# A change to a kernel

A Trainium2 kernel in raw Bass. Each change is traced through the code before it is run; then its result is given, and at the end why.

## The inputs

From the reference program:

~~~python
kernel_name = 'mk_xattn_ffn_d2_seqx_r4_0a30f8'
~~~

The reference program's inputs, by name, type and shape:

~~~text
x: float32 [16, 112, 256]
ctx_1024: float32 [16, 375, 256]
mask_BxS_bk1: bool [16, 112]
L0_xattn_Wq: float32 [256, 1024]
L0_xattn_Wk: float32 [256, 1024]
L0_xattn_Wv: float32 [256, 1024]
L0_xattn_Wo: float32 [1024, 256]
L0_xattn_bo: float32 [256]
L0_ffn_gate_w: float32 [2, 256]
L0_ffn_w1: float32 [2, 256, 1024]
L0_ffn_b1: float32 [2, 1024]
L0_ffn_w2: float32 [2, 1024, 256]
L0_ffn_b2: float32 [2, 256]
L0_ffn_sw1: float32 [256, 1024]
L0_ffn_sb1: float32 [1024]
L0_ffn_sw2: float32 [1024, 256]
L0_ffn_sb2: float32 [256]
L1_ffn_weight_int8: int8 [256, 256]
L1_ffn_weight_scale: float32 [256, 1]
L1_ffn_bias: float32 [256]
~~~

## The kernel

This version passes the check below. Parts that the changes do not touch are left out, as marked.

~~~python
from contextlib import ExitStack
import concourse.bass as bass
from concourse import mybir
F32 = mybir.dt.float32
F32R = mybir.dt.float32r
BF16 = mybir.dt.bfloat16
I8 = mybir.dt.int8
U8 = mybir.dt.uint8
I32 = mybir.dt.int32
ALU = mybir.AluOpType
ACT = mybir.ActivationFunctionType
AX = mybir.AxisListType
P = 128
LN_EPS = 1e-5
# ... lines 15 to 19 left out
NORM_OPS = 13
# ... lines 21 to 25 left out
def build_program(nc, x, ctx_t, ctx_n, row_mask, wq, wk, wv, wo, bo, gate, ffn_up, ffn_b1, ffn_down, ffn_b2,
                  w_int8, w_scale, q_bias, out):
    S, B, D = x.shape
# ... lines 29 to 43 left out
    GB = 4
# ... lines 45 to 61 left out
    def is_slot(s):
        return 0 <= s < NS and SEGMENTS[s][0] == "slot"
    with ExitStack() as ctx:
        def sb(name, shape, dt=F32, stack=ctx):
            return stack.enter_context(nc.sbuf_tensor(name, shape, dt))
        def sem(name):
            return ctx.enter_context(nc.semaphore(name))
        bank = [ctx.enter_context(nc.psum_tensor(f"bank{i}", [P, 512], F32)) for i in range(8)]
        bank_b = [bank[6 + i][:, :].bitcast(BF16) for i in range(2)]
        heads_bank = [bank[6], bank[7]]
        x_all = sb("x_all", [S, B, D])
        ident = sb("ident", [P, P])
        ident_b = sb("ident_b", [P, P], BF16)
        bo_row = sb("bo_row", [S, D])
        xn_t = sb("xn_t", [P, KT, B, S])
        class Norm:
            def __init__(self, name, n):
                self.stats = sb(f"{name}_stats", [S, n, 6])
                self.moments = sb(f"{name}_moments", [S, n, 2])
                self.var = sb(f"{name}_var", [S, n])
                self.half = sb(f"{name}_half", [S, n])
                self.bits = sb(f"{name}_bits", [S, n], I32)
                self.rstd = self.bits[:, :].bitcast(F32)
                self.term = sb(f"{name}_term", [S, n])
                self.step = sem(f"{name}_step")
        norm1, norm2, norm3, norm4 = Norm("norm1", B), Norm("norm2", 2), Norm("norm3", GB), Norm("norm4", B)
        b1_col = sb("b1_col", [P, 3, MT])
        b2_part = sb("b2_part", [P, 3, KT])
        b2_col = sb("b2_col", [P, KT])
        gate_in = sb("gate_in", [P, KT, 2])
        gate_diff = sb("gate_diff", [P, KT])
        gate_row = sb("gate_row", [S, D])
        gate_work = sb("gate_work", [P, D])
        gate_rep = gate_work[:, 0:KT * S].rearrange("p (k s) -> p k s", k=KT)
        gate_sum = sb("gate_sum", [S, 2])
        upto = sb("upto", [S, S], BF16)
        ones_b = sb("ones_b", [S, P], BF16)
        ones = sb("ones", [P, 2])
        chosen = sb("chosen", [S, 2], BF16)
        chosen_sum = sb("chosen_sum", [S, 2], BF16)
        token = sb("token", [S, B])
        from_end = sb("from_end", [S, B])
        rank = sb("rank", [S, 2])
        offset = sb("offset", [S, 2])
        place = sb("place", [S, B], I32)
        place_now = sb("place_now", [S, 1], I32)
        mask_words = sb("mask_words", [S, B // 4], I32)
        mask_u8 = mask_words[:, :].bitcast(U8)
        mask_bias = sb("mask_bias", [S, B])
        neg_max = sb("neg_max", [S, HH])
        row_sum = sb("row_sum", [S, HH])
# ... lines 113 to 118 stand in the diff
        out_scale = sb("out_scale", [P, KT])
        abs_row = sb("abs_row", [P, 1])
        abs_all = sb("abs_all", [P, 1])
        x_scale_rcp = sb("x_scale_rcp", [P, 1])
        x_scale = sb("x_scale", [P, 1])
        with ExitStack() as shared:
            wo_hi, wo_lo = (sb(f"wo_{n}", [P, H // 2, D], F32R, shared) for n in ("hi", "lo"))
        stage = [sb(f"stage{i}", [P, 2048]) for i in range(2)]
        up_hi, up_lo, down_hi, down_lo = {}, {}, {}, {}
        def ffn_weights(e, stack):
            up_hi[e] = sb(f"up_hi{e}", [P, KT, HID], F32R, stack)
            up_lo[e] = sb(f"up_lo{e}", [P, KT, HID], F32R, stack)
            down_hi[e] = sb(f"down_hi{e}", [P, MT, D], F32R, stack)
            down_lo[e] = sb(f"down_lo{e}", [P, MT, D], F32R, stack)
        ffn_weights(SHARED_W, ctx)
        with ExitStack() as attn:
            wq_hi, wq_lo = up_hi[SHARED_W], up_lo[SHARED_W]
            wk_hi, wk_lo = (t[SHARED_W][:, :, :].rearrange("p m d -> p (m d)").rearrange("p (k n) -> p k n", k=KT)
                            for t in (down_hi, down_lo))
            wq_sb = sb("wq_sb", [P, KT, INNER], F32, attn)
            xq_hi, xq_lo = (sb(f"xq_{n}", [P, KT, 2 * S], F32R, attn) for n in ("hi", "lo"))
            wv_hi, wv_lo = (sb(f"wv_{n}", [P, KT, INNER], F32R, attn) for n in ("hi", "lo"))
            ctx_raw = sb("ctx_raw", [P, KT, CP], F32, attn)
            ctx_hi, ctx_lo = ([sb(f"ctx_{n}{i}", [P, KT, CP], F32R, attn) for i in range(2)] for n in ("hi", "lo"))
            k_parts, q_parts = [None, None], [None, None]
            k_parts[0] = sb("k_parts0", [P, 2, PAIRS, CP], F32R, attn)
            q_parts[0] = sb("q_parts0", [P, 2, PAIRS, 2 * S], F32R, attn)
            wo_sb = sb("wo_sb", [P, H // 2, D], F32, attn)
            k_parts[1] = sb("k_parts1", [P, 2, PAIRS, CP], F32R, attn)
            q_parts[1] = sb("q_parts1", [P, 2, PAIRS, 2 * S], F32R, attn)
            v_sb = [sb(f"v{c}", [CJ, JT, 512], F32, attn) for c in range(2)]
            probs = [sb(f"probs{i}", [S, C], F32, attn) for i in range(HH)]
            probs_t = [sb(f"probs_t{i}", [CJ, JT, S], F32, attn) for i in range(QUAD)]
            with ExitStack() as shared:
                heads_t = sb("heads_t", [P, PAIRS, S], F32, shared)
            heads_hi = sb("heads_hi", [P, PAIRS, S], F32R, attn)
        with ExitStack() as ffn:
            xs_hi, xs_lo = ([sb(f"xs_{n}{e}", [P, KT, GT], F32R, ffn) for e in range(2)] for n in ("hi", "lo"))
            ffn_weights(FIRST_W, ffn)
            ffn_weights(SECOND_W, ffn)
            hid = [sb(f"hid{i}", [P, GT], F32, ffn) for i in range(2)]
            hid_hi, hid_lo = ([sb(f"hid_{n}{i}", [P, GT], F32R, ffn) for i in range(3)] for n in ("hi", "lo"))
            y_t = sb("y_t", [P, KT, GT], F32, ffn)
            xn_more = sb("xn_more", [S, 2 * D], F32, ffn)
            xn += [xn_more[:, i * D:(i + 1) * D] for i in range(2)]
            rows_in = [sb(f"rows_in{i}", [S, GB, D], F32, ffn) for i in range(2)]
            y_rows = [sb(f"y_rows{i}", [S, 2 * D], F32, ffn) for i in range(2)]
            idle_hid = sb("idle_hid", [P, 2, MT], F32, ffn)
            idle_pair = sb("idle_pair", [P, 2, MT, 2], F32R, ffn)
            idle_row = sb("idle_row", [2, 2 * D], F32, ffn)
            b2_both = sb("b2_both", [P, KT], F32, ffn)
# ... lines 170 to 172 left out
            which = sb("which", [P, CHOSEN], I32, ffn)
# ... lines 174 to 214 left out
        weights_hi = sem("weights_hi")
        weights_split = sem("weights_split")
        ctx_loaded = sem("ctx_loaded")
        ctx_rounded = sem("ctx_rounded")
        ctx_split = sem("ctx_split")
        consts = sem("consts")
        pool_step = sem("pool_step")
        xn_ready = [sem(f"xn_ready{i}") for i in range(3)]
        xn_turned = [sem(f"xn_turned{i}") for i in range(3)]
        xn_t_ready = [sem(f"xn_t_ready{i}") for i in range(3)]
        bo_added = sem("bo_added")
        proj_ready = [sem(f"proj_ready{i}") for i in range(2)]
        proj_used = [sem(f"proj_used{i}") for i in range(2)]
        hi_ready = sem("hi_ready")
        scores_ready = sem("scores_ready")
        max_ready = sem("max_ready")
        exp_ready = sem("exp_ready")
        rcp_ready = sem("rcp_ready")
        probs_ready = sem("probs_ready")
        turned_ready = sem("turned_ready")
        probs_t_ready = [sem(f"probs_t_ready{i}") for i in range(2)]
        heads_ready = sem("heads_ready")
        heads_t_ready = sem("heads_t_ready")
        heads_split = sem("heads_split")
        wo_rounded = sem("wo_rounded")
        wo_split = sem("wo_split")
        wo_ready = sem("wo_ready")
        x_added = sem("x_added")
        gate_step = sem("gate_step")
        gate_turned = sem("gate_turned")
        gate_row_ready = sem("gate_row_ready")
        lists_ready = sem("lists_ready")
        blank_ready = sem("blank_ready")
        blanked = sem("blanked")
        gate_summed = sem("gate_summed")
        chosen_ready = sem("chosen_ready")
        counted = sem("counted")
        rank_ready = sem("rank_ready")
        place_ready = sem("place_ready")
        sum_ready = sem("sum_ready")
        scattered = sem("scattered")
        total_ready = sem("total_ready")
        which_step = sem("which_step")
        which_ready = sem("which_ready")
        idle_step = sem("idle_step")
        idle_ready = sem("idle_ready")
        b2_ready = sem("b2_ready")
        rows_loaded = [sem(f"rows_loaded{i}") for i in range(2)]
        rows_turned = sem("rows_turned")
        rows_hi = sem("rows_hi")
        y_rows_ready = sem("y_rows_ready")
        stored = [sem(f"stored{i}") for i in range(2)]
# ... lines 267 to 272 stand in the diff
        up_ready = sem("up_ready")
        relu_ready = sem("relu_ready")
        hid_rounded = sem("hid_rounded")
        hid_ready = sem("hid_ready")
        down_ready = sem("down_ready")
        y_ready = sem("y_ready")
        y_turned = sem("y_turned")
        y_added = sem("y_added")
        ring_n_loaded = [sem(f"ring_n_loaded{i}") for i in range(9)]
        ring_t_loaded = [sem(f"ring_t_loaded{i}") for i in range(9)]
        energy_ready = sem("energy_ready")
        masked_ready = sem("masked_ready")
        neg_ready = sem("neg_ready")
        p2_ready = sem("p2_ready")
        p2_turned = sem("p2_turned")
        p2_t_ready = sem("p2_t_ready")
        rcp2_ready = sem("rcp2_ready")
        mix_ready = sem("mix_ready")
        x2_added = sem("x2_added")
        scale_step = sem("scale_step")
        all_max = sem("all_max")
        out_scale_ready = sem("out_scale_ready")
        extreme_step = sem("extreme_step")
        mask_ready = sem("mask_ready")
        ratio_ready = sem("ratio_ready")
        clip_ready = sem("clip_ready")
        own_ratio_ready = sem("own_ratio_ready")
        clipped = sem("clipped")
        xi_turned = sem("xi_turned")
        xi_t_ready = sem("xi_t_ready")
        acc_ready = sem("acc_ready")
        abs_zeroed = sem("abs_zeroed")
        ident_b_ready = sem("ident_b_ready")
        out_t_ready = sem("out_t_ready")
        out_turned = sem("out_turned")
        result_ready = sem("result_ready")
        out_stored = sem("out_stored")
        block = ctx.enter_context(nc.Block())
        PAIR_UNIT, Q_UNIT, K_UNIT, V_UNIT = -1, 0, 1, 5
        COUNT_COL = D
        Y_OUT = 1
        def turn_y_stage(s):
            if s + 1 == FIRST_SLOT or s == NS - 1:
                return 4
            return 3 if s == NS - 2 else 6
        def turn_rows_stage(s):
            return 6 if s + 1 == FIRST_SLOT else 3
        def down_banks(s):
            return (bank[3], bank[4]) if s % 2 == 0 else (bank[5], bank[6])
        MISC_BANK, IDLE_BANK = bank[7], bank[6]
        def energy_bank(t):
            return bank[t % 2]
# ... lines 325 to 339 left out
        class Units:
# ... lines 341 to 359 left out
            def first(self, which):
                return next(k for step in self.steps() for k in step if k % 2 == which)
# ... lines 362 to 384 left out
        for c in range(2):
            for src, hi, lo in ((wk, wk_hi, wk_lo), (wv, wv_hi, wv_lo)):
                half = slice(512 * c, 512 * c + 512)
# ... lines 388 to 432 left out
        def _(eng):
# ... lines 434 to 438 left out
            def load_wq(c):
                half = slice(512 * c, 512 * c + 512)
# ... lines 441 to 507 left out
                r = t % NR
                if t >= NR:
                    eng.wait_ge(energy_ready, t - NR + 1)
                eng.dma_start(ring_t[r][:, :, 0:C], ctx_t[t]).then_inc(ring_t_loaded[r], 16)
                if t >= NR:
                    eng.wait_ge(mix_ready, t - NR + 1)
                eng.dma_start(ring_n[r], ctx_n[t].rearrange("(j p) d -> p j d", j=JT)).then_inc(ring_n_loaded[r], 16)
            eng.wait_ge(scattered, 16 * B)
            load_rows(0)
            load_piece(EXPERT_PIECE + 3)
            load_rows(1)
            eng.wait_ge(which_ready, 1)
            experts = [eng.value_load(which[0:1, i:i + 1], min_val=1, max_val=2) for i in range(CHOSEN)]
            load_chosen(0, experts[0])
            load_rows(2)
            load_rows(3)
            store_rows(0)
            load_chosen(1, experts[1])
            load_rows(4)
            store_rows(1)
            load_chosen(2, experts[2])
            store_rows(2)
            eng.wait_ge(weights_split, len(PIECES))
            load_ring(0)
            load_ring(1)
            eng.wait_ge(down_ready, FIRST_SLOT + SLOTS - 1)
            store_rows(3)
            load_ring(2)
            eng.wait_ge(down_ready, FIRST_SLOT + SLOTS)
            store_rows(4)
            for t in range(3, 2 + len(ring_late)):
                load_ring(t)
            eng.wait_ge(y_merged, 2)
            for t in range(2 + len(ring_late), B):
                load_ring(t)
            for i in range(NG):
                for j in range(2):
                    eng.wait_ge(result_ready, 2 * i + j + 1)
                    b = GB * i + 2 * j
                    eng.dma_start(out[:, b:b + 2, :], result[i][:, 2 * D * j:2 * D * j + 2 * D]
                                  .rearrange("s (g d) -> s g d", g=2)).then_inc(out_stored, 16)
            eng.wait_ge(out_stored, 16 * 2 * NG)
        @block.gpsimd
        def _(eng):
            eng.memset(ctx_raw[:, :, C:CP], 0.0).then_inc(consts, 1)
            eng.memset(ident[:, :], 0.0).then_inc(pool_step, 1)
            eng.wait_ge(pool_step, 1)
            eng.affine_select(out=ident[:, :], in_=ident[:, :], compare_op=ALU.not_equal, fill=1.0, base=0,
                              pattern=[[-1, P]], channel_multiplier=1).then_inc(consts, 1)
            eng.memset(ident_b[:, :], 0.0).then_inc(pool_step, 1)
            eng.wait_ge(pool_step, 2)
            eng.affine_select(out=ident_b[:, :], in_=ident_b[:, :], compare_op=ALU.not_equal, fill=1.0, base=0,
# ... lines 560 to 565 stand in the diff
            eng.memset(chosen_sum[:, :], 0.0).then_inc(lists_ready, 1)
            eng.iota(place[:, :], pattern=[[S, B]], base=0, channel_multiplier=1).then_inc(pool_step, 1)
            eng.wait_ge(pool_step, 5)
            eng.affine_select(out=upto[:, :], in_=upto[:, :], compare_op=ALU.is_ge, fill=0.0, base=0,
                              pattern=[[1, S]], channel_multiplier=-1).then_inc(lists_ready, 1)
            eng.tensor_copy(token[:, :], place[:, :]).then_inc(pool_step, 1)
            eng.wait_ge(pool_step, 6)
            eng.tensor_scalar(from_end[:, :], token[:, :], -1.0, float(ROWS), ALU.mult, ALU.add).then_inc(lists_ready, 1)
            def add_bo(b):
                eng.wait_ge(xn_ready[0], b + 1)
                eng.tensor_tensor(x_all[:, b, :], x_all[:, b, :], bo_row[:, :], ALU.add).then_inc(bo_added, 1)
            def batch(b, last=False):
                for c, u in ((0, 2 * b), (1, 2 * b + 1)):
                    for s in range(HH):
                        g = HH * u + s
                        if s == 4 and c == 1 and not last:
                            add_bo(b + 1)
                        scattering = s == 4 and c == 1 and not (isinstance(b, int) and b < 2)
                        if scattering:
                            eng.wait_ge(place_ready, b - 1)
                        eng.wait_ge(rcp_ready, g + 1)
                        eng.tensor_tensor(probs[s][:, :], probs[s][:, :], row_rcp[:, s:s + 1].broadcast_to([S, C]),
                                          ALU.mult).then_inc(probs_ready, 1)
                        if scattering:
                            scatter(b - 2, xn[1])
            def scatter(b, rows):
                to = place[:, b:b + 1] if isinstance(b, int) else place_now[:, :]
                eng.indirect_dma_start(routed, bass.IndirectOffsetOnAxis(to, 0), rows, None).then_inc(scattered, 16)
            eng.wait_ge(bo_loaded, 16)
            add_bo(0)
            batch(0)
            eng.wait_ge(blanked, 16)
            batch(1)
            with eng.Fori(2, B - 1) as b:
                batch(b)
            batch(B - 1, last=True)
            eng.wait_ge(place_ready, B - 1)
            scatter(B - 2, xn[1])
            scatter(B - 1, xn[0])
            def gather(g):
                if g >= 2:
                    eng.wait_ge(y_merged, g - 1)
                for j in range(GB):
                    b = GB * g + j
                    eng.indirect_dma_start(y_back[g % 2][:, j, :], None, answers,
                                           bass.IndirectOffsetOnAxis(place[:, b:b + 1], 0)) \
                       .then_inc(gathered[g % 2], 16)
            for h in range(2):
                eng.wait_ge(stored[h], 16 * SLOTS)
            for g in range(NG):
                gather(g)
# ... lines 617 to 623 left out
        def _(eng):
# ... lines 625 to 664 left out
            def exponential(visit, v, i):
                r = QUAD * v + i
                eng.wait_ge(max_ready, QUAD * visit + i + 1)
                eng.activation(probs[r][:, :], SCORE_BANKS[i][0:S, 0:C], ACT.Exp,
                               bias=neg_max[:, r:r + 1], accum_out=row_sum[:, r:r + 1]).then_inc(exp_ready, 1)
# ... lines 670 to 743 left out
            def normalise_group(g):
# ... lines 745 to 747 left out
                for j in range(GB):
                    eng.activation(xn[j], x_all[:, GB * g + j, :], ACT.Identity, scale=norm3.rstd[:, j:j + 1],
                                   bias=shift3[:, j:j + 1]).then_inc(xn_ready[2], 1)
# ... lines 751 to 760 left out
            def y_out(s):
# ... lines 762 to 766 left out
                for k in range(KT):
                    eng.activation(y_t[:, k, :], down_banks(s)[k][:, 0:GT], ACT.Identity, bias=output_bias(s, k)) \
# ... lines 769 to 781 left out
            def relu(s, m):
# ... lines 783 to 786 left out
                if is_slot(s) and s - FIRST_SLOT == 2 and m == 0:
                    eng.wait_ge(which_ready, 2)
                bias = hidden_bias(s, m)
                o = eng.activation(hid[n % 2][:, :], bank[n % 3][:, 0:GT], ACT.Relu, bias=bias)
                if not is_slot(s):
                    o = eng.activation(hid_hi[n % 3][:, :], bank[n % 3][:, 0:GT], ACT.Relu, bias=bias)
                o.then_inc(relu_ready, 1)
            eng.wait_ge(mask_ready, 1)
            for s in range(NS):
                for m in range(MT):
                    relu(s, m)
                    if (s, m) in SPLIT_AT:
                        i, h = SPLIT_AT[s, m]
                        if i >= CHOSEN_PIECE:
                            eng.wait_ge(down_ready, s)
                        piece_hi(i, h)
                    if s == 0 and m == 6:
                        for j in range(2):
                            tokens_out(1, B - 2 + j, bank[6][:, KT * S * j:KT * S * (j + 1)])
                    if s >= 1 and m == Y_OUT:
                        y_out(s - 1)
                    if m == turn_y_stage(s) + 1 and is_slot(s - 1):
                        y_rows_out(s - 1)
                    if m == turn_rows_stage(s) + 1 and is_slot(s + 1):
                        rows_out(s + 1)
                    if s == NS - 1 and m == 5:
                        normalise_group(0)
            group_out(0)
            y_out(NS - 1)
            def masked(t):
                eng.wait_ge(energy_ready, t + 1)
                if t >= 2:
                    eng.wait_ge(p2_turned, t - 1)
                eng.activation(energy[t % 2], energy_bank(t)[0:S, 0:C], ACT.Identity,
                               scale=XSCALE, bias=mask_bias[:, t:t + 1]).then_inc(masked_ready, 1)
            def soft(t):
                j = t % HH
                eng.wait_ge(neg_ready, t + 1)
                eng.activation(attn_p[t % 2], energy[t % 2], ACT.Exp, bias=neg_max[:, j:j + 1],
                               accum_out=row_sum[:, j:j + 1]).then_inc(p2_ready, 1)
            def attn_out(t):
                eng.wait_ge(p2_turned, t + 1)
                eng.activation(attn_t[t % 2][:, :, :], turned_bank(t)[0:CJ, 0:JT * S]
                               .rearrange("p (j s) -> p j s", j=JT), ACT.Copy).then_inc(p2_t_ready, 1)
            for t in range(B):
                masked(t)
                if t >= 1:
                    attn_out(t - 1)
                soft(t)
                if t % GB == 1 and t // GB + 1 < NG:
                    normalise_group(t // GB + 1)
# ... lines 838 to 843 stand in the diff
                for j in range(VECTOR_RATIOS[i], GB):
                    b = GB * i + j
                    o = eng.activation(ratio[i % 2][:, j * D:(j + 1) * D], x_all[:, b, :], ACT.Identity,
                                       scale=ratio_scale[:, b:b + 1], bias=ratio_shift[:, b:b + 1])
                o.then_inc(ratio_ready, 1)
            def xi_out(i):
                eng.wait_ge(xi_turned, i + 1)
                if i >= 2:
                    eng.wait_ge(acc_ready, KT * (i - 1))
                eng.activation(xi_t[i % 2][:, :, :], bank_b[i % 2][:, 0:KT * GT]
                               .rearrange("p (k t) -> p k t", k=KT), ACT.Copy).then_inc(xi_t_ready, 1)
            def answers_out(i):
                for part in (slice(0, GT),) if i < NG - 1 else (slice(0, 2 * S), slice(2 * S, GT)):
                    for k in range(KT):
                        eng.wait_ge(acc_ready, KT * i + k + 1)
                        eng.activation(out_t[i][:, k, part], bank[2 * (i % 2) + k][:, part], ACT.Identity,
                                       scale=out_scale[:, k:k + 1], bias=qb_col[:, k:k + 1]).then_inc(out_t_ready, 1)
            eng.wait_ge(scale_step, 7)
            ratios(0)
            ratios(1)
            ratios(2)
            xi_out(0)
            xi_out(1)
            eng.wait_ge(out_scale_ready, 1)
            eng.wait_ge(late_loaded, 16 * 3)
            answers_out(0)
            xi_out(2)
            answers_out(1)
            xi_out(NG - 1)
            answers_out(NG - 2)
            answers_out(NG - 1)
        @block.vector
        def _(eng):
            def piece_lo(i, h=None):
                _, hi, lo, place = PIECES[i]
                if i < FFN_PIECE:
                    eng.wait_ge(weights_hi, i + 1)
                    eng.tensor_tensor(lo, place, hi.bitcast(F32), ALU.subtract).then_inc(weights_split, 1)
                else:
                    for k in range(2) if h is None else (h,):
                        eng.wait_ge(weights_hi, hi_halves(i) + k + 1)
                        o = eng.tensor_tensor(piece_half(lo, k), piece_half(place, k), piece_half(hi, k).bitcast(F32),
                                              ALU.subtract)
                        if k == 1:
                            o.then_inc(weights_split, 1)
                        elif i == FFN_PIECE + 1:
                            o.then_inc(down_half, 1)
            def ctx_rest(b, e):
                eng.wait_ge(ctx_rounded, b + 1)
                eng.tensor_tensor(ctx_lo[e][:, :, :], ctx_raw[:, :, :], ctx_hi[e][:, :, :].bitcast(F32), ALU.subtract) \
                   .then_inc(ctx_split, 1)
            def norm_stats(norm, j, b):
                eng.bn_stats(norm.stats[:, j, :], x_all[:, b, :]).then_inc(norm.step, 1)
            def norm_moments(norm, j):
                eng.bn_aggr(norm.moments[:, j, :], norm.stats[:, j, :]).then_inc(norm.step, 1)
            def norm_op(norm, base, i, cols):
                var, half, term, bits, rstd = (t[:, cols] for t in (norm.var, norm.half, norm.term, norm.bits,
                                                                    norm.rstd))
                if i != 1:
                    eng.wait_ge(norm.step, base + i)
                if i == 0:
                    o = eng.tensor_scalar(var, norm.moments[:, cols, 1], LN_EPS, None, ALU.add)
                elif i == 1:
                    o = eng.tensor_scalar(half, norm.moments[:, cols, 1], LN_EPS, -0.5, ALU.add, ALU.mult)
                elif i == 2:
                    o = eng.tensor_scalar(bits, var.bitcast(I32), 1, None, ALU.arith_shift_right)
                elif i == 3:
                    o = eng.tensor_scalar(bits, bits, -1.0, RSQRT_MAGIC, ALU.mult, ALU.add)
                elif cols == slice(0, 1):
                    if i % 3 == 1:
                        o = eng.tensor_scalar(term, rstd, rstd, None, ALU.mult)
                    elif i % 3 == 2:
                        o = eng.tensor_scalar(term, term, half, None, ALU.mult)
                    else:
                        o = eng.tensor_scalar(rstd, term, 1.5, rstd, ALU.add, ALU.mult)
                elif i % 3 == 1:
                    o = eng.tensor_tensor(term, rstd, rstd, ALU.mult)
                elif i % 3 == 2:
                    o = eng.tensor_tensor(term, term, half, ALU.mult)
                else:
                    o = eng.scalar_tensor_tensor(out=rstd, in0=term, scalar=1.5, in1=rstd, op0=ALU.add, op1=ALU.mult)
                o.then_inc(norm.step, 1)
            def norm_batches(norm, base, first, n):
                for b in range(first, first + n):
                    norm_stats(norm, b, b)
                eng.wait_ge(norm.step, base + n)
                for b in range(first, first + n):
                    norm_moments(norm, b)
                for i in range(NORM_OPS):
                    norm_op(norm, base + 2 * n, i, slice(first, first + n))
                eng.wait_ge(norm.step, base + 2 * n + NORM_OPS)
# ... lines 935 to 952 left out
            def normalise(which, norm, b, j, dest):
                return eng.tensor_scalar(dest, x_all[:, b, :], norm.moments[:, j, 0:1],
                                         norm.rstd[:, bass.ds(j, 1)], ALU.subtract, ALU.mult) \
# ... lines 956 to 961 left out
            def pair_rest(t, e):
                eng.wait_ge(xn_t_ready[0], t + 1)
                cols = slice(e * S, (e + 1) * S)
                eng.tensor_tensor(xq_lo[:, :, cols], TOKENS_BANK[:, 0:KT * S].rearrange("p (k s) -> p k s", k=KT),
                                  xq_hi[:, :, cols].bitcast(F32), ALU.subtract).then_inc(xq_split, 1)
            def unit_lo(f, k, cf, odd):
                eng.wait_ge(hi_ready, f.hi_count(k))
                if k <= Q_UNIT:
                    ps, dest = queries(f, k, odd)
                    eng.scalar_tensor_tensor(out=dest(q_parts[cf], 1), in0=ps, scalar=SCALE,
                                             in1=dest(q_parts[cf], 0).bitcast(F32), op0=ALU.mult, op1=ALU.subtract) \
                       .then_inc(proj_used[k % 2], 1)
                else:
                    eng.tensor_tensor(k_parts[cf][:, 1, k - K_UNIT, :], bank[k % 2][:, 0:CP],
                                      k_parts[cf][:, 0, k - K_UNIT, :].bitcast(F32), ALU.subtract) \
# ... lines 977 to 983 left out
            def pair_rcp(visit, v, i):
                r = QUAD * v + i
                eng.wait_ge(exp_ready, QUAD * visit + i + 2)
                eng.reciprocal(row_rcp[:, r:r + 2], row_sum[:, r:r + 2]).then_inc(rcp_ready, 2)
# ... lines 988 to 991 left out
            def heads_rest(u):
                eng.wait_ge(heads_t_ready, u + 1)
                eng.tensor_tensor(heads_lo[:, :, :],
                                  HEADS_BANK[:, 0:PAIRS * S].rearrange("p (a s) -> p a s", a=PAIRS),
                                  heads_hi[:, :, :].bitcast(F32), ALU.subtract).then_inc(heads_split, 1)
# ... lines 997 to 1000 left out
            def split_shared(s):
# ... lines 1002 to 1005 left out
                eng.tensor_tensor(xs_lo[s % 2][:, :, :], src, xs_hi[s % 2][:, :, :].bitcast(F32), ALU.subtract) \
                   .then_inc(xs_ready, 1)
            def batch(pair, odd, first=False, last=False):
# ... lines 1009 to 1011 left out
                for c, u, project, bf, units, later_units in halves(pair, odd, last):
                    steps = later_units.steps()
                    for v in range(2):
# ... lines 1015 to 1030 left out
                        if c == 1 and v == 0 and not first and not last:
                            norm_stats(norm2, 0, b - 1)
                            eng.wait_ge(norm2.step, (2 + NORM_OPS) * (b - 1) + 1)
# ... lines 1034 to 1042 left out
                        elif half:
                            raw, hi, lo, rounded, split = attention_weights(half[0])
                            eng.wait_ge(rounded, half[1] + 1)
                            eng.tensor_tensor(piece_half(lo, half[1]), piece_half(raw, half[1]),
                                              piece_half(hi, half[1]).bitcast(F32), ALU.subtract).then_inc(split, 1)
# ... lines 1048 to 1065 left out
                        if c == 1 and not first and not last:
                            norm2_steps(b - 1, 7 * v + 4, min(7 * v + 7, NORM_OPS))
                        if c == 1 and v == 1 and not first and not last:
                            eng.wait_ge(norm2.step, (2 + NORM_OPS) * (b - 1) + 2 + NORM_OPS)
# ... lines 1070 to 1074 left out
                        if c == 0 and v == 0 and second_batch:
                            eng.wait_ge(small_loaded, 16 * SMALL_LOADS)
                            eng.tensor_tensor(gate_diff[:, :], gate_in[:, :, 1], gate_in[:, :, 0], ALU.subtract) \
# ... lines 1078 to 1094 left out
            def norm2_steps(b, start, stop):
                for i in range(start, stop):
                    norm_op(norm2, (2 + NORM_OPS) * b + 2, i, slice(0, 1))
            def norm1_steps(n):
                base, rest = 2 * GB + 2 * NORM_OPS, B - GB
# ... lines 1100 to 1104 left out
                if n == 7:
                    eng.wait_ge(norm1.step, base + rest)
                    for b in range(GB, B):
                        norm_moments(norm1, b)
                if 8 <= n <= 12:
                    for i in range(3 * (n - 8), min(3 * (n - 8) + 3, NORM_OPS)):
                        norm_op(norm1, base + 2 * rest, i, slice(GB, B))
                if n == 13:
                    eng.wait_ge(norm1.step, base + 2 * rest + NORM_OPS)
            norm_batches(norm1, 2 + NORM_OPS, 1, GB - 1)
# ... lines 1115 to 1129 left out
            eng.tensor_scalar(mask_bias[:, :], mask_u8, 1.0, NEG_BIG, ALU.subtract, ALU.mult).then_inc(mask_ready, 1)
# ... lines 1131 to 1135 left out
            LAST = slice(B - 2, B)
            def finish_attention(n):
                base = (2 + NORM_OPS) * (B - 2)
                if n == 0:
                    norm_stats(norm2, 0, B - 2)
                if n == 1:
# ... lines 1142 to 1144 left out
                    eng.wait_ge(norm2.step, base + 2)
                    for j in range(2):
                        norm_moments(norm2, j)
                if 2 <= n < 4:
                    done = 7 * (n - 2)
                    for i in range(done, min(done + 7, NORM_OPS)):
                        norm_op(norm2, base + 4, i, slice(0, 2))
                if n == 4:
                    eng.wait_ge(norm2.step, base + 4 + NORM_OPS)
# ... lines 1154 to 1164 left out
                if n == 5:
# ... lines 1166 to 1169 left out
                    eng.tensor_tensor(idle_pair[:, :, :, 1], idle_hid[:, :, :], idle_pair[:, :, :, 0].bitcast(F32),
                                      ALU.subtract).then_inc(idle_step, 1)
                if n == 6:
                    eng.tensor_tensor(offset[:, :], chosen[:, :], from_end[:, LAST], ALU.mult).then_inc(rank_ready, 1)
                    eng.wait_ge(counted, B - 1)
                    eng.tensor_tensor(rank[:, :], token[:, LAST], MISC_BANK[0:S, 0:2], ALU.subtract) \
# ... lines 1176 to 1211 left out
            def rows_rest(s):
                eng.wait_ge(rows_hi, slots_upto(s))
                for k in range(KT):
                    o = eng.tensor_tensor(xs_lo[s % 2][:, k, :], (MISC_BANK, down_banks(s)[0])[k][:, 0:GT],
                                          xs_hi[s % 2][:, k, :].bitcast(F32), ALU.subtract)
# ... lines 1217 to 1224 left out
            def norm3_base(g):
                return (2 * GB + NORM_OPS) * g
# ... lines 1227 to 1235 left out
            def norm3_moments(g):
                eng.wait_ge(norm3.step, norm3_base(g) + GB)
# ... lines 1238 to 1241 left out
            def norm3_ops(g, start, stop):
                for i in range(start, min(stop, NORM_OPS)):
                    norm_op(norm3, norm3_base(g) + 2 * GB, i, slice(0, GB))
                if stop >= NORM_OPS:
                    eng.wait_ge(norm3.step, norm3_base(g + 1))
                    eng.scalar_tensor_tensor(out=shift3[:, :], in0=norm3.moments[:, :, 0], scalar=-1.0,
                                             in1=norm3.rstd, op0=ALU.mult, op1=ALU.mult).then_inc(norm3_ready, 1)
            for s in range(NS):
                for m in range(MT):
# ... lines 1251 to 1255 left out
                    eng.tensor_tensor(hid_lo[n % 3][:, :], hid[n % 2][:, :], hid_hi[n % 3][:, :].bitcast(F32),
                                      ALU.subtract).then_inc(hid_ready, 1)
# ... lines 1258 to 1276 left out
                    if s == NS - 1:
# ... lines 1278 to 1282 left out
                        if m == 4:
                            norm3_ops(0, 5, NORM_OPS)
# ... lines 1285 to 1288 left out
                        if m == 7:
                            norm3_moments(1)
                            norm3_ops(1, 0, NORM_OPS)
# ... lines 1292 to 1296 left out
            def rcp2(t):
                eng.wait_ge(p2_ready, t + 1)
                j = t % HH
                eng.reciprocal(row_rcp[:, j:j + 1], row_sum[:, j:j + 1]).then_inc(rcp2_ready, 1)
            def update(t):
                eng.wait_ge(mix_ready, t + 1)
                eng.wait_ge(rcp2_ready, t + 1)
                j = t % HH
                eng.scalar_tensor_tensor(out=x_all[:, t, :], in0=mixed_bank(t)[0:S, 0:D],
                                         scalar=row_rcp[:, j:j + 1], in1=x_all[:, t, :],
                                         op0=ALU.mult, op1=ALU.add).then_inc(x2_added, 1)
            def largest_x(t, e):
                eng.tensor_reduce(extreme[:, e, t:t + 1], x_all[:, t, :], AX.X, (ALU.max, ALU.min)[e]) \
                   .then_inc(extreme_step, 1)
            def last_moments(t):
                eng.wait_ge(norm4.step, max(2 * t, 1))
                norm_moments(norm4, t)
            def last_stats(t):
                norm_stats(norm4, t, t)
                for e in range(2):
                    largest_x(t, e)
            for t in range(B + 2):
                if t < B:
                    largest(t)
                if t >= B:
                    eng.wait_ge(x2_added, t - 2)
                    last_stats(t - 3)
                    last_moments(t - 4)
                if t >= 2:
                    update(t - 2)
                if 1 <= t < B + 1:
                    rcp2(t - 1)
                if 3 <= t < B:
                    eng.wait_ge(x2_added, t - 2)
                    last_stats(t - 3)
                    if t >= 4:
                        last_moments(t - 4)
                if t == 1:
                    y_update(NS - 1)
                if t == 2:
                    eng.wait_ge(late_loaded, 16 * 3)
                    eng.wait_ge(down_ready, NS)
                    eng.tensor_copy(wi[:, :, :].rearrange("p k n -> p (k n)"), wi_raw).then_inc(scale_step, 1)
                if t // GB < NG - 2:
                    g = t // GB + 2
                    if t % GB == 0:
                        norm3_merge(g)
                    if t % GB == 1:
                        norm3_stats(g)
                    if t % GB == 2:
                        norm3_moments(g)
                        norm3_ops(g, 0, 5)
                    if t % GB == 3:
                        norm3_ops(g, 5, NORM_OPS)
            eng.wait_ge(x2_added, B)
# ... lines 1352 to 1374 stand in the diff
                                     in1=norm4.rstd[:, :], op0=ALU.mult, op1=ALU.mult).then_inc(scale_step, 1)
            eng.wait_ge(all_max, 1)
            eng.tensor_scalar(x_scale[:, :], abs_all[:, :], 1.0 / QMAX, QUANT_EPS, ALU.mult, ALU.max) \
               .then_inc(scale_step, 1)
            eng.wait_ge(scale_step, 4)
            eng.reciprocal(x_scale_rcp[:, :], x_scale[:, :]).then_inc(scale_step, 1)
            eng.wait_ge(scale_step, 5)
            for dest, per_token in ((ratio_scale, norm4.rstd), (ratio_shift, mean_rstd[:, :])):
                eng.tensor_scalar(dest[:, :], per_token, x_scale_rcp[0:S, 0:1], None, ALU.mult) \
                   .then_inc(scale_step, 1)
            def own_ratios(i):
                if i >= 2:
                    eng.wait_ge(clip_ready, i - 1)
                for j in range(VECTOR_RATIOS[i]):
                    b = GB * i + j
                    eng.tensor_scalar(ratio[i % 2][:, j * D:(j + 1) * D], x_all[:, b, :],
                                      norm4.moments[:, b, 0:1], ratio_scale[:, b:b + 1],
                                      ALU.subtract, ALU.mult).then_inc(own_ratio_ready, 1)
            def quantise(i):
                if VECTOR_RATIOS[i] < GB:
                    eng.wait_ge(ratio_ready, i + 1)
                eng.wait_ge(own_ratio_ready, sum(VECTOR_RATIOS[:i + 1]))
                eng.tensor_scalar(ratio[i % 2][:, :], ratio[i % 2][:, :], QMAX, -QMAX - 1.0, ALU.min, ALU.max) \
                   .then_inc(clipped, 1)
                eng.wait_ge(clipped, i + 1)
                if i >= 3:
                    eng.wait_ge(xi_turned, i - 2)
                eng.tensor_scalar(xi[i % 3][:, :, :].rearrange("s g d -> s (g d)"), ratio[i % 2][:, :],
                                  ROUND_MAGIC, ROUND_MAGIC, ALU.add, ALU.subtract).then_inc(clip_ready, 1)
            def add_answers(i):
                for h in range(2):
                    b = GB * i + 2 * h
                    eng.wait_ge(out_turned, 2 * i + h + 1)
                    eng.tensor_tensor(result[i][:, 2 * D * h:2 * D * h + 2 * D].rearrange("s (b d) -> s b d", b=2),
                                      x_all[:, b:b + 2, :], bank[4 + h][0:S, :].rearrange("s (b d) -> s b d", b=2),
                                      ALU.add).then_inc(result_ready, 1)
            eng.wait_ge(scale_step, 6)
            own_ratios(0)
            own_ratios(1)
            for i in range(NG):
                quantise(i)
                if i + 2 < NG:
                    own_ratios(i + 2)
            for i in range(NG):
                add_answers(i)
        @block.tensor
        def _(eng):
            def turn_tokens(which, b, psum, rows=None):
                eng.wait_ge(xn_ready[which], b + 1)
                rows = xn[which] if rows is None else rows
                for k in range(KT):
# ... lines 1426 to 1479 left out
            def quad_scores(visit, units, c, v, odd):
# ... lines 1481 to 1484 left out
                heads = [slice(DH * e, DH * e + DH) for e in range(2)]
# ... lines 1486 to 1893 left out
~~~

## The check

Each version is built for the chip and then run in the instruction-level simulator with its race detector on. The run must end, and the outputs must be finite and agree with the reference within bounds. A version can fail by a data race, a semaphore race, a deadlock, NaN or inf, wrong values, a read of memory that it has not written, or a refusal by the build. The simulator fills memory that was never written with NaN and refuses most reads of bytes that still belong to an earlier tile. The race detector takes semaphore waits and drains, with what follows from them, as order. Queue order serves between TensorE's matmuls and transposes, except in the row-tile case below; on another engine it does not order a compute instruction's write after an earlier compute instruction's read, whatever the distance. It also counts as data races, when nothing orders them, two engines on one PSUM bank and 32-partition quadrant, reads included; two matmuls from different row tiles of one tiling mode into one bank and quadrant; and two Pool instructions in which different Q7 cores both read or both write the same 16 partitions, the cores being counted from each operand's start partition. A wait on an engine's compute instruction covers its earlier compute instructions. Most reads of SBUF or PSUM bytes last written under another tensor's name are refused, padding included.

## Change 1, to the kernel above

~~~diff
--- before.py
+++ after.py
@@ -113,6 +113,7 @@
         row_rcp = sb("row_rcp", [S, HH])
         xn = [sb(f"xn{i}", [S, D])[:, :] for i in range(2)]
         extreme = sb("extreme", [S, 2, B])
+        eps_col = sb("eps_col", [S, 1])
         heads_lo = sb("heads_lo", [P, PAIRS, S], F32R)
         ws_col = sb("ws_col", [P, KT])
         qb_col = sb("qb_col", [P, KT])
@@ -267,6 +268,7 @@
         gathered = [sem(f"gathered{i}") for i in range(2)]
         y_merged = sem("y_merged")
         norm3_ready = sem("norm3_ready")
+        root_ready = sem("root_ready")
         late_loaded = sem("late_loaded")
         xs_step = sem("xs_step")
         xs_ready = sem("xs_ready")
@@ -560,6 +562,7 @@
                               pattern=[[-1, P]], channel_multiplier=1).then_inc(ident_b_ready, 1)
             eng.memset(xn[1], 0.0).then_inc(blank_ready, 1)
             eng.memset(abs_row[:, :], 0.0).then_inc(abs_zeroed, 1)
+            eng.memset(eps_col[:, :], LN_EPS).then_inc(abs_zeroed, 1)
             eng.memset(ones_b[:, :], 1.0).then_inc(pool_step, 1)
             eng.memset(upto[:, :], 1.0).then_inc(pool_step, 1)
             eng.memset(ones[:, :], 1.0).then_inc(lists_ready, 1)
@@ -838,6 +841,11 @@
                 if t % GB == 2 and t // GB + 1 < NG:
                     group_out(t // GB + 1)
             attn_out(B - 1)
+            eng.wait_ge(abs_zeroed, 2)
+            for cols in (slice(0, B - 4), slice(B - 4, B)):
+                eng.wait_ge(norm4.step, 2 * cols.stop)
+                eng.activation(norm4.var[:, cols], norm4.moments[:, cols, 1], ACT.Sqrt, bias=eps_col[0:S, 0:1]) \
+                   .then_inc(root_ready, 1)
             def ratios(i):
                 if i >= 2:
                     eng.wait_ge(clip_ready, i - 1)
@@ -1352,23 +1360,21 @@
             norm_stats(norm4, B - 1, B - 1)
             last_moments(B - 2)
             last_moments(B - 1)
-            eng.wait_ge(norm4.step, 2 * B)
-            for i in range(NORM_OPS):
-                norm_op(norm4, 2 * B, i, slice(0, B))
-                if i in (2, 4):
-                    largest_x(B - 1, i // 2 - 1)
-                if i == 10:
-                    eng.wait_ge(extreme_step, 2 * B)
-                    for e in range(2):
-                        eng.tensor_tensor(extreme[:, e, :], extreme[:, e, :], norm4.moments[:, :, 0],
-                                          ALU.subtract).then_inc(extreme_step, 1)
-            eng.wait_ge(norm4.step, 2 * B + NORM_OPS)
+            largest_x(B - 1, 0)
+            largest_x(B - 1, 1)
+            eng.wait_ge(root_ready, 2)
+            eng.reciprocal(norm4.rstd, norm4.var[:, :]).then_inc(norm4.step, 1)
+            eng.wait_ge(extreme_step, 2 * B)
+            for e in range(2):
+                eng.tensor_tensor(extreme[:, e, :], extreme[:, e, :], norm4.moments[:, :, 0], ALU.subtract) \
+                   .then_inc(extreme_step, 1)
+            eng.wait_ge(norm4.step, 2 * B + 1)
             eng.wait_ge(extreme_step, 2 * B + 2)
             for e in range(2):
                 eng.tensor_tensor(extreme[:, e, :], extreme[:, e, :], norm4.rstd[:, :], ALU.mult) \
                    .then_inc(extreme_step, 1)
             eng.wait_ge(extreme_step, 2 * B + 4)
-            eng.wait_ge(abs_zeroed, 1)
+            eng.wait_ge(abs_zeroed, 2)
             eng.tensor_reduce(abs_row[0:S, :], extreme[:, :, :], AX.XY, ALU.max, apply_absolute_value=True) \
                .then_inc(scale_step, 1)
             eng.scalar_tensor_tensor(out=mean_rstd[:, :], in0=norm4.moments[:, :, 0], scalar=-1.0,
~~~

### Trace

1. The diff in order.
 - Hunk 1 adds the SBUF tensor `eps_col` [S, 1], F32.
 - Hunk 2 adds the semaphore `root_ready`.
 - Hunk 3 adds a Pool memset of `eps_col` to LN_EPS, which increments `abs_zeroed`. That semaphore now has two increments.
 - Hunk 4 adds, on ScalarE after `attn_out(B - 1)`, a wait on `abs_zeroed` and two Sqrt activations. They read `norm4.moments[:, cols, 1]`, write `norm4.var[:, cols]`, wait on `norm4.step`, and increment `root_ready`.
 - Hunk 5 removes on VectorE the wait for `2 * B`, the 13 `norm_op` steps and the wait for `2 * B + NORM_OPS`. In their place come `largest_x` twice, a wait for `root_ready` 2, a reciprocal into `norm4.rstd`, and a wait for `2 * B + 1`. The `abs_zeroed` wait goes from 1 to 2.

2. Does `eps_col` have a writer under its own name before its first read? Pool writes all of [S, 1] with one memset. ScalarE first executes `eng.wait_ge(abs_zeroed, 2)`. The two increments both come from the Pool queue, and both are required to reach 2, so both memsets have completed. The growth is 4 bytes per partition, so no space sum is needed.

3. Is the bias operand legal? The Trainium skill's page on ScalarE gives `func(scale * in + bias)` with bias as a per-partition [P, 1] pointer, and `eps_col[0:S, 0:1]` has that form. `Sqrt` is listed as a usable function. Input and output are both [S, n] F32 in SBUF, the input with step 2. Variance plus LN_EPS is positive, so the later reciprocal stays finite. That page measures sqrt error at up to 58 ULP on [1,2), small beside the values used here.

4. Count the increments of `norm4.step`, all on VectorE. `norm_stats` and `norm_moments` each add 1.
 - Trip t = 3: `last_stats(0)` gives 1. The moments are guarded by `if t >= 4`.
 - Trip t = 4: `last_stats(1)` gives 2, then `last_moments(0)` gives 3.
 - Trip t = 5: `last_stats(2)` gives 4, then `last_moments(1)` gives 5.
 - Trip t = 6: stats(3) gives 6, moments(2) gives 7.
 So stats(k) is increment 2k for k of at least 1, and moments(k) is increment 2k + 3 while the loop runs.
 - Trip t = B - 1: stats(B - 4) is 2B - 8, moments(B - 5) is 2B - 7.
 - Trip t = B: stats(B - 3) is 2B - 6, moments(B - 4) is 2B - 5.
 - Trip t = B + 1: stats(B - 2) is 2B - 4, moments(B - 3) is 2B - 3.
 - After the loop: stats(B - 1) is 2B - 2, moments(B - 2) is 2B - 1, moments(B - 1) is 2B.

5. Does the wait before the second Sqrt cover its columns? For `cols = slice(B - 4, B)` the wait is `2 * B`, the last of the increments before the reciprocal. All moments are complete, and that read is ordered.

6. Does the wait before the first Sqrt cover its columns? For `cols = slice(0, B - 4)` the wait is 2(B - 4) = 2B - 8. The read takes moments of columns 0 to B - 5. By step 4, value 2B - 8 is reached by stats(B - 4), while the writer of column B - 5 is moments(B - 5), increment 2B - 7. The stats run one token ahead of the moments, so the wait falls one increment short. With B = 16 as an illustration: the wait is 24, the read takes columns 0 to 11, and moments(11) is increment 25. Columns up to B - 6 are covered, since 2(B - 6) + 3 = 2B - 9.

7. Could another chain order moments(B - 5) before the activation? ScalarE has just run `attn_out(B - 1)`, which waited for `p2_turned` B. That needs `soft(B - 1)`, which waited for `neg_ready` B.
 - The `largest(B - 1)` call stands at the start of trip t = B - 1, before moments(B - 5) at that trip's end. The chain through it therefore does not cover the write.
 - In the same trip `update(B - 3)` and `rcp2(B - 2)` also precede the moments. Waits on their increments do not cover the write either.
 - The first later VectorE increment in a TensorE-facing role is `x2_added` B - 1 from `update(B - 2)` in trip B. A wait for it before the last probability turn would cover it. The TensorE lines for this phase are left out. `mix(B - 1)` itself needs `p2_t_ready` from `attn_out(B - 1)`, so its bank wait can follow the turn. No printed line puts such a wait before the turn.
 - `abs_zeroed` comes from Pool and orders nothing about the moments.
 The question stays open against the version: write and read of `norm4.moments[:, B - 5, 1]` sit on two engines with no printed order.

8. Can the new waits form a cycle? ScalarE waits for `norm4.step` 2B, which needs all updates and therefore `mix_ready` B. That needs `attn_out(B - 1)`, already issued earlier on ScalarE. VectorE waits for `root_ready` only after producing 2B. ScalarE's `scale_step` 7 wait stands after the Sqrts. No cycle forms.

9. Check what the removed VectorE block carried. `extreme` reaches 2B through trips for tokens 0 to B - 2 plus the two new calls for B - 1, before the wait for `2 * B`. The subtractions then bring 2B + 2 and the multiplications 2B + 4. Their read of all moments follows `root_ready` 2, which follows `norm4.step` 2B. The reciprocal is increment 2B + 1, awaited before the multiply and before `mean_rstd`. Its read of `var` follows both Sqrts. Those counts agree, and `scale_step` keeps its numbers.

10. Weighing: the allocation, operands, Pool increments, cycle check and tail counts all close. The short wait in step 6 does not. In time VectorE may well have finished column B - 5 before ScalarE arrives, so values would probably look right, yet for this pair the race detector takes only semaphore waits and drains, with what follows from them, as order. A data race on `norm4_moments` is the expected first failure. The remaining doubt is an unprinted TensorE wait.

Verdict before the run: it fails with a data race (chance of passing: 8 in 100).

### Result

The version failed with a data race.

~~~text
RaceCondition: Single-core race (core 0)
READ(norm4_moments) without proper synchronization with prior op WRITE(norm4_moments) which is DVE instruction #1572, but this READ is only synchronized with DVE instructions through #1569.
Prior Instruction I-3849 : DVE BNStatsAggregate wait:S[norm4_step]>=22 out=[dt.float32@norm4_moments_set+22:[[32, 112], [1, 2]]] in=[dt.float32@norm4_stats_set+66:[[96, 112], [1, 6]]]  update:S[norm4_step]++1
Current Instruction I-1905 : ACT Activation wait:S[norm4_step]>=24 out=[dt.float32@norm4_var_set:[[16, 112], [1, 12]]] in=[dt.float32@norm4_moments_set+1:[[32, 112], [2, 12]], dt.float32@eps_col_set:[[1, 112], [1, 1]], 1, 0] func=ActivationFunctionType.Sqrt  update:S[root_ready]++1
~~~

## Trying a fix

Step 6 found this fault. With B = 16, `norm4_moments_set+22` is column 11, written by `last_moments(11)` (its wait 22); its increment is number 25. The Sqrt over 12 columns waits for 24, the increment of `norm_stats` for token 12, DVE #1569. The first wait needs one more, while the second must stay at 2 * B.

~~~diff
--- before.py
+++ after.py
@@ -844,5 +844,5 @@
             eng.wait_ge(abs_zeroed, 2)
             for cols in (slice(0, B - 4), slice(B - 4, B)):
-                eng.wait_ge(norm4.step, 2 * cols.stop)
+                eng.wait_ge(norm4.step, min(2 * cols.stop + 1, 2 * B))
                 eng.activation(norm4.var[:, cols], norm4.moments[:, cols, 1], ACT.Sqrt, bias=eps_col[0:S, 0:1]) \
                    .then_inc(root_ready, 1)
~~~

The first Sqrt now waits for 25, the increment of moments(11), and all earlier columns come before it on VectorE. The second still waits for 32. A plain `+ 1` on both would deadlock, since increment 33 is the reciprocal, which waits for `root_ready` 2. No storage or count changes. The remaining risks are an unprinted user of `abs_zeroed` and int8 roundings that move with the new square root; both look small. Chance of passing: 90 in 100.

The patched version passed the check.

The run confirms that the one changed wait closes the race and that the check finds no second fault behind it; the patched version was not run on a chip. The patch cures the fault and adds no more order than the read needs. It keeps both Sqrt slices and gives up only the first slice's start before moments(11). No other printed wait has this slip, and the unprinted users of `abs_zeroed` that the forecast feared caused no failure.

## Why change 1 failed

A reader on another engine must be ordered after the last write that it reads, by a wait that covers that write's increment or by another chain of waits. The message reports that neither ordered this one. The Trainium skill's overview likewise calls unsynced concurrent access to one memory a real hazard.

Before the change VectorE itself read the moments, after `eng.wait_ge(norm4.step, 2 * B)`, which covered them all.

On a chip the Sqrt could read that column before it is written, though the earlier attention chain makes that unlikely in time (not run).

The trace in hindsight. The forecast was right, by the real cause, and step 6 decided it. Steps 4 and 5 hold on a recount: the tail gives 2B - 2, 2B - 1 and 2B, so the second wait covers every column. Step 7 left open whether a left-out TensorE wait ordered the write; the result settles that, since the message finds the write unordered. The patched version's pass agrees with steps 8 and 9, which found no cycle and consistent tail counts. Step 2 was wrong to infer from a growth of 4 bytes that no space sum is needed, since a small tensor can also overflow a full memory; that `eps_col` fits is shown by the build.

To carry over. When a reader on another engine waits on a counter shared by two interleaved kinds of instruction, number the increments in issue order and check that the threshold includes the last writer read or that another chain of waits orders it, above all where one kind runs a token ahead.
